# A change to a kernel

A Trainium2 kernel in raw Bass. Each change is traced through the code before it is run; then its result is given, and at the end why.

## The kernel

This version passes the check below. Parts that the changes do not touch are left out, as marked.

~~~python
from contextlib import ExitStack
import concourse.bass as bass
from concourse import mybir
F32 = mybir.dt.float32
F32R = mybir.dt.float32r
BF16 = mybir.dt.bfloat16
I32 = mybir.dt.int32
U32 = mybir.dt.uint32
ALU = mybir.AluOpType
ACT = mybir.ActivationFunctionType
AX = mybir.AxisListType
P = 128
EPS = 1e-5
NEG = -1e30
CAP = 40.0
def lm_tower(nc, ids, W0, w1_tok, wqkv0, wproj0, bproj0, router_w, router_b, expert_w, gate_up_b,
# ... lines 17 to 19 left out
    D = out.shape[1]
    B = 2
    TB = NT // B
    T = TB * P
    KT = KD // P
    KC = D // P
    H, HD = 16, 16
    G = H // 4
    NG = B * G
    NE = router_w.shape[2]
    HC = w1.shape[1]
    QC = T // 512
    CW = 4 * HD
    KR = 6 * HD
    Q_PARTS, K_PARTS = (0, 0, 0, 1, 1, 2), (0, 1, 2, 0, 1, 0)
    STRIPS = [(qc, i, 512 - P * max(0, i - 4 * qc)) for qc in range(QC) for i in range(4 * qc + 4)]
    NC_ = T // 512
    NS = len(STRIPS)
    UNITS = [(m, pair) for m in range(NS) for pair in range(2)]
    NU = len(UNITS)
    LAST = {qc: max(m for m, s in enumerate(STRIPS) if s[0] == qc) for qc in range(QC)}
    scratch = nc.dram_tensor("qk_parts", (2, 2, 3, B * D, T), BF16, kind="Internal").ap()
    with ExitStack() as ctx:
        semaphores = []
        def sem(name):
            semaphores.append(ctx.enter_context(nc.semaphore(name)))
            return semaphores[-1]
# ... lines 47 to 49 left out
        def sb(name, shape, dt=F32, scope=ctx):
            return scope.enter_context(nc.sbuf_tensor(name, shape, dt))
        ps = ctx.enter_context(nc.psum_tensor("ps", [P, 8, 512], F32))
# ... lines 53 to 68 left out
        ident = sb("ident", [P, P])
        identb = sb("identb", [P, P], BF16)
        mask_qk = sb("mask_qk", [P, P], BF16)
# ... lines 72 to 89 left out
        def embed_phase():
            with ExitStack() as scope:
# ... lines 92 to 191 left out
                def _(pe):
                    pe.wait_ge(const_made, 1 + 9)
                    pe.wait_ge(w_in["tok"], 1 + 16)
                    with pe.Fori(0, B) as b:
                        for t in range(TB + 1):
                            if t < TB:
                                pe.wait_ge(gathered[t], 16 * (b + 1))
                                pe.wait_ge(rows_Tc, 1 + TB * b + max(t - 1, 0))
                                for k in range(KT):
                                    last = nc.tensor.transpose(ps[:, t % 2, k * P:(k + 1) * P],
                                                               rows[:, t, k * P:(k + 1) * P], ident[:])
                                last.then_inc(rows_T, 1)
                            if t >= 1:
                                pe.wait_ge(rows_Tc, 1 + TB * b + t)
                                pe.wait_ge(h_ready, 1 + TB * b + max(t - 2, 0))
                                for k in range(KT):
                                    last = nc.tensor.matmul(ps[:, 2 + (t - 1) % 2, 0:D],
# ... lines 209 to 212 left out
                    for n in range(len(W_BLOCKS) // 4):
                        if n >= 4:
                            pe.wait_ge(wT_lo, 1 + n - 3)
                        for i in range(4):
                            kind, r, c = W_BLOCKS[4 * n + i]
                            src = (sgn_w1 if kind == "w1" else sgn_w2)[:, r, c * P:(c + 1) * P]
                            last = nc.tensor.transpose(ps[:, 4 + n % 4, i * P:(i + 1) * P], src, ident[:])
# ... lines 220 to 263 left out
        def ln_tensor(pe, n):
            for c in range(NC_):
                pe.wait_ge(xn_done, 1 + TB * n + 4 * c + 4)
                for k in range(KC):
                    for i in range(4):
                        last = nc.tensor.transpose(ps[:, KC * c + k, i * P:(i + 1) * P],
# ... lines 270 to 276 left out
        def qkv_phase(layer, v_all):
            with ExitStack() as scope:
                xT = sb(f"xT{layer}", [P, KC, T], scope=scope)
                splits = sb(f"splits{layer}", [P, 2, 3, 512], BF16, scope=scope)
                rest = sb(f"rest{layer}", [P, 2, 512], scope=scope)
# ... lines 282 to 285 left out
                def _(dve):
                    with dve.Fori(0, B) as b:
# ... lines 288 to 290 left out
                        for u in range(NF):
# ... lines 292 to 298 left out
                            nc.vector.tensor_tensor(splits[:, u % 2, 2, :], rest[:, u % 2, :], splits[:, u % 2, 1, :],
                                                    ALU.subtract).then_inc(qk_lo, 1)
                @block.scalar
                def _(act):
                    with act.Fori(0, B) as b:
# ... lines 304 to 307 left out
                        for u in range(NF):
                            act.wait_ge(qk_ps, 1 + NF * m + u + 1)
                            act.wait_ge(qk_out[u % 2], 1 + 16 * (NF // 2 * m + u // 2))
                            nc.scalar.activation(splits[:, u % 2, 0, :], ps[:, 4 + u % 2, :], ACT.Copy,
                                                 scale=factor(u)).then_inc(qk_hi, 1)
                        for t in range(TB):
                            act.wait_ge(v_ps, 1 + TB * m + t + 1)
                            plain(act)
                            nc.scalar.activation(v_all[:, bass.ds(b * G, G), t, :],
# ... lines 317 to 319 left out
                def _(pe):
                    if layer == 0:
                        pe.wait_ge(w_in["qkv0"], 1 + 16)
                    else:
                        pe.wait_ge(w_in["rest"], 1 + 16 * 10)
                    with pe.Fori(0, B) as b:
# ... lines 326 to 330 left out
                        for u in range(NF):
                            qk, f, c = u // 4, u // 2 % 2, u % 2
                            pe.wait_ge(qk_r, 1 + NF * m + max(u - 1, 0))
                            for k in range(KC):
                                last = nc.tensor.matmul(ps[:, 4 + u % 2, :],
# ... lines 336 to 338 left out
                            last.then_inc(qk_ps, 1)
                        for t in range(TB):
                            pe.wait_ge(v_done, 1 + TB * m + max(t - 1, 0))
                            for k in range(KC):
                                last = nc.tensor.matmul(ps[:, 6 + t % 2, 0:D], xT[:, k, t * P:(t + 1) * P],
                                                        wqkv_sb[layer][:, k, 2 * D:3 * D],
                                                        start=(k == 0), stop=(k == KC - 1))
                            last.then_inc(v_ps, 1)
                @block.sync
                def _(sp):
                    with sp.Fori(0, B) as b:
                        m = b + B * layer
                        for u in range(NF):
                            qk, f, c = u // 4, u // 2 % 2, u % 2
                            sp.wait_ge(qk_lo, 1 + NF * m + u + 1)
                            dst = scratch[layer, qk, :, bass.ds(b * D + f * P, P), c * 512:(c + 1) * 512]
                            sp.dma_start(dst.rearrange("r p t -> p r t"),
                                         splits[:, u % 2, :, :]).then_inc(qk_out[u % 2], 16)
                    for x in range(2):
                        sp.wait_ge(qk_out[x], 1 + 16 * NF // 2 * B * (layer + 1))
                if layer == 0:
                    @block.gpsimd
                    def _(pool):
                        pool.wait_ge(w_in["rest"], 1 + 16 * 10)
                        with pool.Fori(0, B) as b:
                            pool.wait_ge(xn_done, 1 + TB * (b + 1))
                            for t in range(TB):
# ... lines 366 to 372 stand in the diff
            for qk, parts in ((0, Q_PARTS), (1, K_PARTS)):
                for r, part in enumerate(parts):
                    src = scratch[layer, qk, part, bass.ds(it * CW, CW), :]
                    sp.dma_start(stacks[r * HD:(r + 1) * HD, i, qk, :, :],
                                 src.rearrange("(j d) t -> d j t", d=HD)).then_inc(stack_in[layer][i], 16)
# ... lines 378 to 388 stand in the diff
            diag = i >= 4 * qc
            q0 = qc * 512 + 512 - cols
            last = nc.tensor.matmul(dst[:, 0:cols], stack[0:rows_, 1, j, i * P:(i + 1) * P],
                                    stack[0:rows_, 0, j, q0:q0 + cols], start=True, stop=not diag)
            if diag:
                last = nc.tensor.matmul(dst[:, 0:P], identb[:], mask_kq[:], start=False, stop=True)
            return last
        def pe_values(pe, n, m, bank, vg, probs, NP):
            qc, i, cols = STRIPS[m]
            if m == 0:
                pe.wait_ge(vg_ready, 1 + n + 1)
            if i == 0:
                pe.wait_ge(oT_done, 1 + QC * n + qc)
            for j in range(4):
                u = 2 * m + j // 2
                last = nc.tensor.matmul(ps[32 * j:32 * j + 32, bank, 512 - cols:512], vg[:, i, j, :],
                                        probs[:, u % NP, j % 2, 0:cols], start=(i == 0), stop=(m == LAST[qc]))
            last.then_inc(pv_done, 1)
        def act_sums(act, n, qc, bank, oT):
            act.wait_ge(pv_done, 1 + NS * n + LAST[qc] + 1)
            act.wait_ge(o_ps, 1 + QC * n + qc)
            nc.scalar.activation(oT[:], ps[:, bank, :], ACT.Copy).then_inc(oT_done, 1)
        def pe_token_major(pe, n, qc, bank, oT):
            pe.wait_ge(oT_done, 1 + QC * n + qc + 1)
            pe.wait_ge(attn_done, 1 + QC * n + qc)
            for i in range(4):
                last = nc.tensor.transpose(ps[:, bank, i * P:(i + 1) * P], oT[:, i * P:(i + 1) * P], ident[:])
            last.then_inc(o_ps, 1)
        def dve_norm(dve, layer, n, it, qc, bank, dsum, rden, attn):
            o = ps[:, bank, :].rearrange("p (i j c) -> p i j c", i=4, j=4)
            dve.wait_ge(o_ps, 1 + QC * n + qc + 1)
            nc.vector.tensor_scalar(dsum[:], o[:, :, :, HD], 1e-9 if layer == 0 else 0.0, None,
                                    ALU.add).then_inc(dsum_done, 1)
            dve.wait_ge(dsum_done, 1 + QC * n + qc + 1)
            nc.vector.reciprocal(rden[:], dsum[:]).then_inc(rden_done, 1)
            dve.wait_ge(rden_done, 1 + QC * n + qc + 1)
            nc.vector.tensor_tensor(
                attn[:, qc * 4:qc * 4 + 4, bass.ds(it * CW, CW)].rearrange("p i (j d) -> p i j d", j=4), o[:, :, :, 0:HD],
# ... lines 427 to 433 stand in the diff
        SQ = ["act" if u % 8 == 1 else "pool" for u in range(NU)]
        CAPPED = [u % 4 != 3 for u in range(NU)]
        def count(flags, u=NU - 1):
# ... lines 437 to 552 stand in the diff
            with ExitStack() as scope:
                attnT = sb(f"attnT{layer}", [P, 2, KC, 512], scope=scope)
                block = scope.enter_context(nc.Block())
                NQ = NT // 4
                @block.tensor
                def _(pe):
                    for n in range(NQ + 1):
                        if n < NQ:
                            for k in range(KC):
                                pe.wait_ge(at_done, 1 + KC * (NQ * layer + max(n - 1, 0)))
                                for i in range(4):
                                    b, t = n * 4 // TB, n * 4 % TB + i
                                    src = attn[:, t, b * D + k * P:b * D + (k + 1) * P]
                                    last = nc.tensor.transpose(ps[:, KC * (n % 2) + k, i * P:(i + 1) * P], src, ident[:])
                                last.then_inc(at_ps, 1)
                        if n >= 1:
                            pe.wait_ge(at_done, 1 + KC * (NQ * layer + n))
                            for i in range(4):
                                t = (n - 1) * 4 + i
                                pe.wait_ge(proj_done, 1 + NT * layer + max(t - 3, 0))
                                for k in range(KC):
                                    last = nc.tensor.matmul(ps[:, 4 + t % 4, 0:D],
                                                            attnT[:, (n - 1) % 2, k, i * P:(i + 1) * P],
                                                            wproj_sb[layer][:, k, :], start=(k == 0), stop=(k == KC - 1))
                                last.then_inc(proj_ps, 1)
# ... lines 578 to 586 left out
                def _(dve):
                    for t in range(NT):
                        dve.wait_ge(proj_ps, 1 + NT * layer + t + 1)
                        nc.vector.tensor_tensor(h[:, t, :], h[:, t, :], ps[:, 4 + t % 4, 0:D],
                                                ALU.add).then_inc(proj_done, 1)
        rw_split, r_ps, r_step, top_done, cw_exp, cw_done, cwT_ps, cwT_done, db_ps, db_done = (
            sem(n) for n in ("rw_split", "r_ps", "r_step", "top_done", "cw_exp", "cw_done", "cwT_ps", "cwT_done",
                             "db_ps", "db_done"))
        gu_ps, sig_done, up_done, g_done, ga_done, a_done, ah_done, al_done, dn_ps, dn_done = (
            sem(n) for n in ("gu_ps", "sig_done", "up_done", "g_done", "ga_done", "a_done", "ah_done", "al_done",
                             "dn_ps", "dn_done"))
        wh_done, wl_done = sem("wh_done"), sem("wl_done")
        ew_in = [sem("ew_in0"), sem("ew_in1")]
# ... lines 600 to 602 left out
        def products(dst, lhs, rhs, n_k, stop=True):
            terms = [(k, a, b) for k in range(n_k) for a, b in ((0, 0), (1, 0), (0, 1))]
            for n, (k, a, b) in enumerate(terms):
                last = nc.tensor.matmul(dst, lhs(a, k), rhs(b, k), start=(n == 0), stop=(n == len(terms) - 1))
            return last
        def experts_phase():
            with ExitStack() as scope:
# ... lines 610 to 655 left out
                def _(dve):
# ... lines 657 to 663 left out
                    def step(ins, k):
                        ins.then_inc(r_step, 1)
                        dve.wait_ge(r_step, 1 + k)
# ... lines 667 to 731 left out
                def _(act):
# ... lines 733 to 737 left out
                    with act.Fori(0, NE // 2) as e2:
                        for par in range(2):
                            e = 2 * e2 + par
                            act.wait_ge(ew_in[par], 1 + 16 * (e2 + 1))
                            act.wait_ge(dn_ps, 1 + 4 * NCH * e - (4 * NCH if par else 0))
                            nc.scalar.activation(w_hl[0][:, par, :], raw[:, par, :], ACT.Copy).then_inc(wh_done, 1)
                            for c in range(NCH):
                                for hc in range(2):
# ... lines 746 to 749 left out
                                    nc.scalar.activation(sig[:, hc, :], ps[:, 2 * hc, :], ACT.Sigmoid,
                                                         bias=sgb_sb[:, e, hc:hc + 1], scale=1.702).then_inc(sig_done, 1)
# ... lines 752 to 756 left out
                def _(pe):
                    with pe.Fori(0, B) as b:
# ... lines 759 to 766 left out
                    for t in range(NT + 1):
                        if t < NT:
                            pe.wait_ge(cwT_done, 1 + max(t - 1, 0))
                            nc.tensor.transpose(ps[0:NE, 5 + t % 2, 0:P], cw[:, t, :], ident[:]).then_inc(cwT_ps, 1)
# ... lines 771 to 776 left out
                    with pe.Fori(0, NE // 2) as e2:
                        for par in range(2):
                            e = 2 * e2 + par
                            pe.wait_ge(wh_done, 1 + e + 1)
                            pe.wait_ge(wl_done, 1 + 1 + e + 1)
                            for c in range(NCH + 1):
                                n = NCH * e + c
                                if c < NCH:
                                    for hc in range(2):
                                        pe.wait_ge(g_done, 1 + 2 * NCH * e + max(2 * c + hc - 1, 0))
                                        for gu in range(2):
                                            f = gu * 2 * P + hc * P
                                            last = products(ps[:, 2 * hc + gu, :],
                                                            lambda x, k: guw[x][:, par, k, f:f + P],
                                                            lambda x, k: x_hl[x][:, k, c * 512:(c + 1) * 512], KC)
                                        last.then_inc(gu_ps, 1)
                                if c >= 1:
                                    pe.wait_ge(al_done, 1 + 2 * n)
                                    for t in range(4):
                                        pe.wait_ge(dn_done, 1 + 4 * NCH * e + max(4 * (c - 2) + t + 1, 0))
                                        products(ps[:, 4 + t, 0:D],
                                                 lambda x, k: a_hl[x][:, (c - 1) % 2, k, t * P:(t + 1) * P],
                                                 lambda x, k: dnw[x][:, par, k, :], 2).then_inc(dn_ps, 1)
        MAXES = [(j, t, k0, min(512, (t + 1) * P - k0)) for t in range(TB) for j in range(4)
                 for k0 in range(0, (t + 1) * P, 512)]
        NM = len(MAXES)
        M_END = 19
        def maxes_after(u):
            return range(NM * min(u, M_END) // M_END, NM * min(u + 1, M_END) // M_END)
        am_ps, am_done, am_all, mT_ps, m_step, m_out = (
            sem(n) for n in ("am_ps", "am_done", "am_all", "mT_ps", "m_step", "m_out"))
# ... lines 808 to 816 stand in the diff
                mx1 = sb("mx1", [P, 4, TB], scope=scope)
                mx2 = sb("mx2", [P, 4, TB], scope=scope)
# ... lines 819 to 831 stand in the diff
                        sp.wait_ge(m_step, 1 + 4 * (n + 1))
                        for x in range(3):
                            sp.dma_start(stacks[KR + x:KR + x + 1, i, 0, :, :].rearrange("o j (t q) -> o (j t) q", q=P),
                                         m_parts[:, x, :]).then_inc(m_out, 16)
                    sp.wait_ge(ones_done, 1 + 1)
# ... lines 837 to 919 stand in the diff
                            dve.wait_ge(am_ps, 1 + NM * n + w + 1)
                            if w == 0:
                                dve.wait_ge(mT_ps, 1 + n)
# ... lines 923 to 929 stand in the diff
                        dve.wait_ge(mT_ps, 1 + n + 1)
                        dve.wait_ge(m_out, 1 + 48 * n)
                        src = ps[0:4 * TB, 7, 0:P]
                        nc.vector.tensor_scalar(m_parts[:, 0, :], src, -1.0, None, ALU.mult).then_inc(m_step, 1)
                        dve.wait_ge(m_step, 1 + 4 * n + 1)
                        nc.vector.scalar_tensor_tensor(m_rest[:], src, -1.0, m_parts[:, 0, :], ALU.mult,
                                                       ALU.subtract).then_inc(m_step, 1)
                        dve.wait_ge(m_step, 1 + 4 * n + 2)
                        nc.vector.tensor_copy(m_parts[:, 1, :], m_rest[:]).then_inc(m_step, 1)
                        dve.wait_ge(m_step, 1 + 4 * n + 3)
                        nc.vector.tensor_tensor(m_parts[:, 2, :], m_rest[:], m_parts[:, 1, :],
                                                ALU.subtract).then_inc(m_step, 1)
# ... lines 942 to 969 stand in the diff
        def mlp_phase():
            with ExitStack() as scope:
                x_hl = [sb(f"mlp_x{n}", [P, KC, T], F32R, scope=scope) for n in range(2)]
                hid = sb("hid", [P, 4, 512], scope=scope)
                hT = [sb(f"hT{n}", [P, 2, HC, 512], F32R, scope=scope) for n in range(2)]
                block = scope.enter_context(nc.Block())
                @block.vector
                def _(dve):
                    with dve.Fori(0, B) as b:
                        ln_vector(dve, b + 3 * B, b)
                        dve.wait_ge(hid_ps, 1 + HC * NC_ * b)
                        ln_low_parts(dve, b + 3 * B, lambda k, c: x_hl[0][:, k, c * 512:(c + 1) * 512],
                                     lambda k, c: x_hl[1][:, k, c * 512:(c + 1) * 512])
                        for c in range(NC_ + 1):
# ... lines 984 to 990 left out
                            if c >= 1:
                                for t in range(4):
# ... lines 993 to 995 left out
                                    nc.vector.tensor_tensor(h[:, w, :], h[:, w, :], ps[:, 6 + t % 2, 0:D],
                                                            ALU.add).then_inc(mo_done, 1)
                @block.gpsimd
                def _(pool):
                    with pool.Fori(0, B) as b:
                        pool.wait_ge(xn_done, 1 + TB * (b + 3 * B + 1))
                        for t in range(TB):
                            nc.gpsimd.tensor_tensor(h[:, b * TB + t, :], h[:, b * TB + t, :], b2_sb[:],
                                                    ALU.add).then_inc(b2_done, 1)
                @block.scalar
                def _(act):
                    with act.Fori(0, B) as b:
# ... lines 1008 to 1020 left out
                def _(pe):
                    with pe.Fori(0, B) as b:
# ... lines 1023 to 1066 left out
        for layer in range(2):
            with ExitStack() as scope:
                v_all = sb(f"v_all{layer}", [P, NG, TB, CW], scope=scope)
                stacks = sb(f"stacks{layer}", [P, 3 if layer else 2, 2, 4, T], BF16, scope=scope)
                attn = sb(f"attn{layer}", [P, TB, B * D], scope=scope)
# ... lines 1072 to 1081 left out
def kernel(**inputs):
# ... lines 1083 to 1086 left out
    D = 256
# ... lines 1088 to 1124 left out
~~~

## The check

Each version is built for the chip and then run in the instruction-level simulator with its race detector on. The run must end, and the outputs must be finite and agree with the reference within bounds. A version can fail by a data race, a semaphore race, a deadlock, NaN or inf, wrong values, a read of memory that it has not written, or a refusal by the build. The simulator fills memory that was never written with NaN and refuses most reads of bytes that still belong to an earlier tile.

## Change 1, to the kernel above

~~~diff
--- before.py
+++ after.py
@@ -366,7 +366,7 @@
                                 nc.gpsimd.tensor_tensor(h[:, b * TB + t, :], h[:, b * TB + t, :], bproj_sb[:],
                                                         ALU.add).then_inc(res_bias, 1)
         stack_in = [[sem(f"stack_in{n}{i}") for i in range(3)] for n in range(2)]
-        stack_free, vg_made, vg_ready, vg_free = sem("stack_free"), sem("vg_made"), sem("vg_ready"), sem("vg_free")
+        vg_made, vg_ready = sem("vg_made"), sem("vg_ready")
         pv_done, oT_done, o_ps, dsum_done, rden_done, attn_done = (
             sem(n) for n in ("pv_done", "oT_done", "o_ps", "dsum_done", "rden_done", "attn_done"))
         def load_stack(sp, layer, it, i, stacks):
@@ -378,11 +378,10 @@
         def make_vg(pool, layer, vg):
             nc.gpsimd.memset(vg[:], 0.0).then_inc(vg_made, 1)
             pool.wait_ge(vg_made, 1 + 2 * layer + 1)
-            nc.gpsimd.memset(vg[:, :, :, HD:HD + 1], 1.0).then_inc(vg_made, 1)
+            nc.gpsimd.memset(vg[:, :, :, :, HD:HD + 1], 1.0).then_inc(vg_made, 1)
             pool.wait_ge(vg_made, 1 + 2 * layer + 2)
-        def copy_values(pool, n, it, vg, v_all):
-            pool.wait_ge(vg_free, 1 + n)
-            nc.gpsimd.tensor_copy(vg[:, :, :, 0:HD],
+        def copy_values(it, i, vg, v_all):
+            nc.gpsimd.tensor_copy(vg[:, i, :, :, 0:HD],
                                   v_all[:, it, :, :].rearrange("p t (j d) -> p t j d", j=4)).then_inc(vg_ready, 1)
         def pe_scores(dst, stack, m, j, rows_):
             qc, i, cols = STRIPS[m]
@@ -427,7 +426,25 @@
                 rden[:].rearrange("p i (j o) -> p i j o", o=1).to_broadcast((P, 4, 4, HD)),
                 ALU.mult).then_inc(attn_done, 1)
         def turn(step, lag, after):
-            return [qc for qc in range(QC - 1) if step == 2 * LAST[qc] + 1 + lag + after]
+            return [qc for qc in range(QC) if step == 2 * LAST[qc] + 1 + lag + after]
+        def reach(n):
+            return 1 + (max(n, 0) if isinstance(n, int) else n)
+        def over_groups(eng, per, tail, step):
+            def rest(it, rnd, i, last):
+                for s in range(tail, NU):
+                    step(it, rnd, i, s)
+                for s in range(tail):
+                    if not last:
+                        step(it + 1, rnd + (i + 1) // per, (i + 1) % per, s)
+                    step(it, rnd, i, NU + s)
+            for s in range(tail):
+                step(0, 0, 0, s)
+            rounds = (NG - 1) // per
+            with eng.Fori(0, rounds) as rnd:
+                for i in range(per):
+                    rest(per * rnd + i, rnd, i, False)
+            for it in range(per * rounds, NG):
+                rest(it, it // per, it % per, it == NG - 1)
         sc_ps, cap_done, e_done, ln_done, mx_done = (
             sem(n) for n in ("sc_ps", "cap_done", "e_done", "ln_done", "mx_done"))
         sq_done = {e: sem(f"sq_{e}") for e in ("pool", "dve", "act")}
@@ -437,116 +454,114 @@
             return sum(1 for x in flags[:u + 1] if x)
         def softplus_attention(v_all, stacks, attn):
             LAG, NP, NX = 6, 6, 4
+            TAIL = LAG + 3
             with ExitStack() as scope:
                 probs = sb("soft_probs", [P, NP, 2, 512], scope=scope)
                 soft = sb("soft", [P, NX, 2, 512], scope=scope)
-                vg = sb("vg0", [P, TB, 4, 32], scope=scope)
+                vg = sb("vg0", [P, 2, TB, 4, 32], scope=scope)
                 oT = sb("oT0", [P, 512], scope=scope)
                 dsum = sb("dsum0", [P, 4, 4], scope=scope)
                 rden = sb("rden0", [P, 4, 4], scope=scope)
                 block = scope.enter_context(nc.Block())
                 @block.sync
                 def _(sp):
-                    with sp.Fori(0, NG // 2) as i2:
-                        for par in range(2):
-                            it = 2 * i2 + par
-                            sp.wait_ge(stack_free, 1 + it + 1)
-                            load_stack(sp, 0, it, par, stacks)
+                    for i in range(2):
+                        load_stack(sp, 0, i, i, stacks)
+                    with sp.Fori(0, NG // 2 - 1) as rnd:
+                        for i in range(2):
+                            sp.wait_ge(sc_ps, 1 + NU * (2 * rnd + i + 1))
+                            load_stack(sp, 0, 2 * rnd + i + 2, i, stacks)
                 @block.tensor
                 def _(pe):
-                    pe.sem_inc(stack_free, 2)
-                    with pe.Fori(0, NG // 2) as i2:
-                        for par in range(2):
-                            it = 2 * i2 + par
-                            pe.wait_ge(stack_in[0][par], 1 + 16 * 12 * (i2 + 1))
-                            for step in range(NU + LAG):
-                                if step < NU:
-                                    u = step
-                                    m, pair = UNITS[u]
-                                    pe.wait_ge(mx_done, 1 + NU * it + u + 1)
-                                    for jj in range(2):
-                                        last = pe_scores(ps[:, 2 * (u % 3) + jj, :], stacks[:, par], m,
-                                                         2 * pair + jj, KR)
-                                    last.then_inc(sc_ps, 1)
-                                v = step - LAG
-                                if v >= 0 and v % 2 == 1:
-                                    for e in ("pool", "dve", "act"):
-                                        if e in SQ[v - 1:v + 1]:
-                                            own = [x == e for x in SQ]
-                                            pe.wait_ge(sq_done[e], 1 + count(own) * it + count(own, v))
-                                    pe_values(pe, it, v // 2, 6, vg, probs, NP)
-                                for qc in turn(step, LAG, 2):
-                                    pe_token_major(pe, it, qc, 7, oT)
-                            pe_token_major(pe, it, QC - 1, 7, oT)
-                            pe.sem_inc(stack_free, 1)
-                            pe.sem_inc(vg_free, 1)
+                    def step(it, rnd, i, s):
+                        if s == 0:
+                            pe.wait_ge(stack_in[0][i], 1 + 16 * 12 * (rnd + 1))
+                        if s < NU:
+                            m, pair = UNITS[s]
+                            pe.wait_ge(mx_done, reach(NU * it + s - 2))
+                            for jj in range(2):
+                                last = pe_scores(ps[:, 2 * (s % 3) + jj, :], stacks[:, i], m, 2 * pair + jj, KR)
+                            last.then_inc(sc_ps, 1)
+                        v = s - LAG
+                        if 0 <= v < NU and v % 2 == 1:
+                            for e in ("pool", "dve", "act"):
+                                if e in SQ[v - 1:v + 1]:
+                                    own = [x == e for x in SQ]
+                                    pe.wait_ge(sq_done[e], 1 + count(own) * it + count(own, v))
+                            pe_values(pe, it, v // 2, 6, vg[:, i], probs, NP)
+                        for qc in turn(s, LAG, 2):
+                            pe_token_major(pe, it, qc, 7, oT)
+                    over_groups(pe, 2, TAIL, step)
                 @block.scalar
                 def _(act):
                     act.preload_act_table_set("natural_log_exp_and_others")
-                    with act.Fori(0, NG) as it:
-                        for u in range(NU):
-                            cols = STRIPS[UNITS[u][0]][2]
-                            x = soft[:, u % NX, :, 0:cols]
-                            if CAPPED[u]:
-                                act.wait_ge(cap_done, 1 + count(CAPPED) * it + count(CAPPED, u))
+                    def step(it, rnd, i, s):
+                        if s < NU:
+                            cols = STRIPS[UNITS[s][0]][2]
+                            x = soft[:, s % NX, :, 0:cols]
+                            if CAPPED[s]:
+                                act.wait_ge(cap_done, 1 + count(CAPPED) * it + count(CAPPED, s))
                             else:
-                                act.wait_ge(sc_ps, 1 + NU * it + u + 1)
-                                act.wait_ge(mx_done, 1 + 3 + NU * it + max(u - NX + 1, 0))
-                                nc.scalar.activation(x, ps[:, 2 * (u % 3):2 * (u % 3) + 2, 0:cols],
+                                act.wait_ge(sc_ps, 1 + NU * it + s + 1)
+                                act.wait_ge(mx_done, reach(NU * it + s - NX + 1))
+                                nc.scalar.activation(x, ps[:, 2 * (s % 3):2 * (s % 3) + 2, 0:cols],
                                                      ACT.Abs).then_inc(abs_done, 1)
                                 own = [not y for y in CAPPED]
-                                act.wait_ge(abs_done, 1 + count(own) * it + count(own, u))
-                            nc.scalar.activation(x, x, ACT.Exp, scale=1.0 if CAPPED[u] else -1.0).then_inc(e_done, 1)
-                            act.wait_ge(e_done, 1 + NU * it + u + 1)
+                                act.wait_ge(abs_done, 1 + count(own) * it + count(own, s))
+                            nc.scalar.activation(x, x, ACT.Exp, scale=1.0 if CAPPED[s] else -1.0).then_inc(e_done, 1)
+                            act.wait_ge(e_done, 1 + NU * it + s + 1)
                             nc.scalar.activation(x, x, ACT.Ln, bias=1.0).then_inc(ln_done, 1)
-                            if u >= 2 and SQ[u - 2] == "act":
-                                pr = probs[:, (u - 2) % NP, :, 0:STRIPS[UNITS[u - 2][0]][2]]
-                                act.wait_ge(mx_done, 1 + 3 + NU * it + u - 1)
-                                nc.scalar.activation(pr, pr, ACT.Square).then_inc(sq_done["act"], 1)
-                            for qc in turn(u, LAG, 0):
-                                act_sums(act, it, qc, 6, oT)
-                        act_sums(act, it, QC - 1, 6, oT)
+                        v = s - 2
+                        if 0 <= v < NU and SQ[v] == "act":
+                            pr = probs[:, v % NP, :, 0:STRIPS[UNITS[v][0]][2]]
+                            act.wait_ge(mx_done, 1 + NU * it + v + 1)
+                            nc.scalar.activation(pr, pr, ACT.Square).then_inc(sq_done["act"], 1)
+                        for qc in turn(s, LAG, 0):
+                            act_sums(act, it, qc, 6, oT)
+                    over_groups(act, 1, TAIL, step)
                 @block.vector
                 def _(dve):
-                    dve.sem_inc(mx_done, 3)
-                    with dve.Fori(0, NG) as it:
-                        for u in range(NU + 1):
-                            if u < NU and CAPPED[u]:
-                                cols = STRIPS[UNITS[u][0]][2]
-                                dve.wait_ge(sc_ps, 1 + NU * it + u + 1)
-                                dve.wait_ge(mx_done, 1 + 3 + NU * it + max(u - NX + 1, 0))
-                                nc.vector.tensor_scalar(soft[:, u % NX, :, 0:cols],
-                                                        ps[:, 2 * (u % 3):2 * (u % 3) + 2, 0:cols],
-                                                        CAP, None, ALU.min).then_inc(cap_done, 1)
-                            if u >= 1:
-                                v = u - 1
-                                cols = STRIPS[UNITS[v][0]][2]
-                                pr = probs[:, v % NP, :, 0:cols]
-                                sc = ps[:, 2 * (v % 3):2 * (v % 3) + 2, 0:cols]
-                                x = soft[:, v % NX, :, 0:cols]
-                                dve.wait_ge(ln_done, 1 + NU * it + v + 1)
-                                dve.wait_ge(pv_done, 1 + NS * it + max(v // 2 - NP // 2 + 1, 0))
-                                if CAPPED[v]:
-                                    nc.vector.tensor_tensor(pr, sc, x, ALU.max).then_inc(mx_done, 1)
-                                else:
-                                    nc.vector.scalar_tensor_tensor(pr, sc, 0.0, x, ALU.max,
-                                                                   ALU.add).then_inc(mx_done, 1)
-                                if SQ[v] == "dve":
-                                    dve.wait_ge(mx_done, 1 + 3 + NU * it + v + 1)
-                                    nc.vector.tensor_tensor(pr, pr, pr, ALU.mult).then_inc(sq_done["dve"], 1)
-                            for qc in turn(u, LAG, 3):
-                                dve_norm(dve, 0, it, it, qc, 7, dsum, rden, attn)
-                        dve_norm(dve, 0, it, it, QC - 1, 7, dsum, rden, attn)
+                    def step(it, rnd, i, s):
+                        if s < NU and CAPPED[s]:
+                            cols = STRIPS[UNITS[s][0]][2]
+                            dve.wait_ge(sc_ps, 1 + NU * it + s + 1)
+                            dve.wait_ge(mx_done, reach(NU * it + s - NX + 1))
+                            nc.vector.tensor_scalar(soft[:, s % NX, :, 0:cols],
+                                                    ps[:, 2 * (s % 3):2 * (s % 3) + 2, 0:cols],
+                                                    CAP, None, ALU.min).then_inc(cap_done, 1)
+                        v = s - 1
+                        if 0 <= v < NU:
+                            cols = STRIPS[UNITS[v][0]][2]
+                            pr = probs[:, v % NP, :, 0:cols]
+                            sc = ps[:, 2 * (v % 3):2 * (v % 3) + 2, 0:cols]
+                            x = soft[:, v % NX, :, 0:cols]
+                            dve.wait_ge(ln_done, 1 + NU * it + v + 1)
+                            dve.wait_ge(pv_done, reach(NS * it + v // 2 - NP // 2 + 1))
+                            if CAPPED[v]:
+                                nc.vector.tensor_tensor(pr, sc, x, ALU.max).then_inc(mx_done, 1)
+                            else:
+                                nc.vector.scalar_tensor_tensor(pr, sc, 0.0, x, ALU.max,
+                                                               ALU.add).then_inc(mx_done, 1)
+                            if SQ[v] == "dve":
+                                dve.wait_ge(mx_done, 1 + NU * it + v + 1)
+                                nc.vector.tensor_tensor(pr, pr, pr, ALU.mult).then_inc(sq_done["dve"], 1)
+                        for qc in turn(s, LAG, 3):
+                            dve_norm(dve, 0, it, it, qc, 7, dsum, rden, attn)
+                    over_groups(dve, 1, TAIL + 1, step)
                 @block.gpsimd
                 def _(pool):
                     make_vg(pool, 0, vg)
-                    with pool.Fori(0, NG) as it:
-                        copy_values(pool, it, it, vg, v_all)
-                        for v in range(NU):
-                            if SQ[v] == "pool":
-                                pr = probs[:, v % NP, :, 0:STRIPS[UNITS[v][0]][2]]
-                                pool.wait_ge(mx_done, 1 + 3 + NU * it + v + 1)
-                                nc.gpsimd.tensor_tensor(pr, pr, pr, ALU.mult).then_inc(sq_done["pool"], 1)
+                    for i in range(2):
+                        copy_values(i, i, vg, v_all)
+                    def step(it, rnd, i, s):
+                        if s < NU and SQ[s] == "pool":
+                            pr = probs[:, s % NP, :, 0:STRIPS[UNITS[s][0]][2]]
+                            pool.wait_ge(mx_done, 1 + NU * it + s + 1)
+                            nc.gpsimd.tensor_tensor(pr, pr, pr, ALU.mult).then_inc(sq_done["pool"], 1)
+                        if s == NU + LAG and not (isinstance(it, int) and it >= NG - 2):
+                            pool.wait_ge(pv_done, 1 + NS * (it + 1))
+                            copy_values(it + 2, i, vg, v_all)
+                    over_groups(pool, 2, TAIL, step)
         abs_done = sem("abs_done")
         at_ps, at_done, proj_ps, proj_done = sem("at_ps"), sem("at_done"), sem("proj_ps"), sem("proj_done")
         def proj_phase(layer, attn):
@@ -808,9 +823,10 @@
         sb_ps, p_done, ones_done = sem("sb_ps"), sem("p_done"), sem("ones_done")
         def softmax_attention(v_all, stacks, attn):
             LAG, NP = 4, 6
+            TAIL = LAG + 3
             with ExitStack() as scope:
                 probs = sb("probs", [P, NP, 2, 512], scope=scope)
-                vg = sb("vg1", [P, TB, 4, 32], scope=scope)
+                vg = sb("vg1", [P, 3, TB, 4, 32], scope=scope)
                 oT = sb("oT1", [P, 512], scope=scope)
                 dsum = sb("dsum1", [P, 4, 4], scope=scope)
                 rden = sb("rden1", [P, 4, 4], scope=scope)
@@ -819,13 +835,8 @@
                 m_rest = sb("m_rest", [4 * TB, P], scope=scope)
                 m_parts = sb("m_parts", [4 * TB, 3, P], BF16, scope=scope)
                 block = scope.enter_context(nc.Block())
-                def triples(eng, body):
-                    full = (NG - 1) // 3
-                    with eng.Fori(0, full) as i3:
-                        for i in range(3):
-                            body(3 * i3 + i, i3, i)
-                    for it in range(3 * full, NG):
-                        body(it, it // 3, it % 3)
+                def last(it):
+                    return isinstance(it, int) and it == NG - 1
                 @block.sync
                 def _(sp):
                     def send_maxima(n, i):
@@ -837,83 +848,74 @@
                     for i in range(3):
                         load_stack(sp, 1, i, i, stacks)
                     send_maxima(0, 0)
-                    for it in range(NG - 3):
+                    for it in range(NG - 1):
                         send_maxima(it + 1, (it + 1) % 3)
-                        sp.wait_ge(stack_free, 1 + 2 + NG + it + 1)
-                        load_stack(sp, 1, it + 3, it % 3, stacks)
-                    for it in range(NG - 3, NG - 1):
-                        send_maxima(it + 1, (it + 1) % 3)
-                def pe_maxes(pe, n, i, units):
-                    for w in units:
-                        j, t, k0, keys = MAXES[w]
-                        diag = k0 + keys == (t + 1) * P
-                        pe.wait_ge(am_done, 1 + NM * n + w + 1)
-                        bank = 4 + w % 2
-                        last = nc.tensor.matmul(ps[:, bank, 0:keys], stacks[0:KR, i, 0, j, t * P:(t + 1) * P],
-                                                stacks[0:KR, i, 1, j, k0:k0 + keys], start=True, stop=not diag)
-                        if diag:
-                            last = nc.tensor.matmul(ps[:, bank, keys - P:keys], identb[:], mask_qk[:],
-                                                    start=False, stop=True)
-                        last.then_inc(am_ps, 1)
-                def pe_max_rows(pe, n, outputs):
-                    pe.wait_ge(am_all, 1 + n + 1)
-                    pe.wait_ge(attn_done, 1 + outputs)
-                    nc.tensor.transpose(ps[0:4 * TB, 7, 0:P], mx1[:].rearrange("p j t -> p (j t)"),
-                                        ident[:]).then_inc(mT_ps, 1)
+                        if it + 3 < NG:
+                            sp.wait_ge(sb_ps, 1 + NU * (it + 1))
+                            load_stack(sp, 1, it + 3, it % 3, stacks)
                 @block.tensor
                 def _(pe):
+                    def maxes(n, i, units):
+                        for w in units:
+                            j, t, k0, keys = MAXES[w]
+                            diag = k0 + keys == (t + 1) * P
+                            pe.wait_ge(am_done, reach(NM * n + w - 1))
+                            bank = 4 + w % 2
+                            scores = nc.tensor.matmul(ps[:, bank, 0:keys], stacks[0:KR, i, 0, j, t * P:(t + 1) * P],
+                                                      stacks[0:KR, i, 1, j, k0:k0 + keys], start=True, stop=not diag)
+                            if diag:
+                                scores = nc.tensor.matmul(ps[:, bank, keys - P:keys], identb[:], mask_qk[:],
+                                                          start=False, stop=True)
+                            scores.then_inc(am_ps, 1)
+                    def max_rows(n):
+                        pe.wait_ge(am_all, 1 + n + 1)
+                        pe.wait_ge(attn_done, 1 + QC * NG + (QC * n - 1 if not isinstance(n, int) or n else 0))
+                        nc.tensor.transpose(ps[0:4 * TB, 7, 0:P], mx1[:].rearrange("p j t -> p (j t)"),
+                                            ident[:]).then_inc(mT_ps, 1)
                     pe.wait_ge(stack_in[1][0], 1 + 16 * 12)
-                    pe_maxes(pe, 0, 0, range(NM))
-                    pe_max_rows(pe, 0, QC * NG)
-                    def group(it, i3, i):
+                    maxes(0, 0, range(NM))
+                    max_rows(0)
+                    def step(it, rnd, i, s):
                         n = NG + it
-                        last_group = isinstance(it, int) and it == NG - 1
-                        pe.wait_ge(m_out, 1 + 48 * (it + 1))
-                        for step in range(NU + LAG):
-                            if step < NU:
-                                u = step
-                                m, pair = UNITS[u]
-                                pe.wait_ge(p_done, 1 + NU * it + u + 1)
-                                for jj in range(2):
-                                    last = pe_scores(ps[:, 2 * (u % 2) + jj, :], stacks[:, i], m,
-                                                     2 * pair + jj, KR + 3)
-                                last.then_inc(sb_ps, 1)
-                                if not last_group:
-                                    if u == 0:
-                                        pe.wait_ge(stack_in[1][(i + 1) % 3], 1 + 16 * 12 * (i3 + 1 + (i == 2)))
-                                    pe_maxes(pe, it + 1, (i + 1) % 3, maxes_after(u))
-                            v = step - LAG
-                            if v >= 0 and v % 2 == 1:
-                                pe.wait_ge(p_done, 1 + 2 + NU * it + v + 1)
-                                pe_values(pe, n, v // 2, 6, vg, probs, NP)
-                            for qc in turn(step, LAG, 2):
-                                pe_token_major(pe, n, qc, 7, oT)
-                            if step == M_END + 1 and not last_group:
-                                pe_max_rows(pe, it + 1, QC * n + 1)
-                        if not last_group:
-                            pe.wait_ge(m_step, 1 + 4 * (it + 2))
-                        pe_token_major(pe, n, QC - 1, 7, oT)
-                        pe.sem_inc(stack_free, 1)
-                        pe.sem_inc(vg_free, 1)
-                    triples(pe, group)
+                        if s == 0:
+                            pe.wait_ge(m_out, 1 + 48 * (it + 1))
+                        if s < NU:
+                            m, pair = UNITS[s]
+                            pe.wait_ge(p_done, reach(NU * it + s - 1))
+                            for jj in range(2):
+                                scores = pe_scores(ps[:, 2 * (s % 2) + jj, :], stacks[:, i], m, 2 * pair + jj, KR + 3)
+                            scores.then_inc(sb_ps, 1)
+                            if not last(it):
+                                if s == 0:
+                                    pe.wait_ge(stack_in[1][(i + 1) % 3], 1 + 16 * 12 * (rnd + (i + 1) // 3 + 1))
+                                maxes(it + 1, (i + 1) % 3, maxes_after(s))
+                        v = s - LAG
+                        if 0 <= v < NU and v % 2 == 1:
+                            pe.wait_ge(p_done, 1 + NU * it + v + 1)
+                            pe_values(pe, n, v // 2, 6, vg[:, i], probs, NP)
+                        for qc in turn(s, LAG, 2):
+                            if qc == QC - 1 and not last(it):
+                                pe.wait_ge(m_step, 1 + 4 * (it + 2))
+                            pe_token_major(pe, n, qc, 7, oT)
+                        if s == M_END + 1 and not last(it):
+                            max_rows(it + 1)
+                    over_groups(pe, 3, TAIL, step)
                 @block.scalar
                 def _(act):
-                    act.sem_inc(p_done, 2)
-                    with act.Fori(0, NG) as it:
+                    def step(it, rnd, i, s):
                         n = NG + it
-                        for u in range(NU):
-                            cols = STRIPS[UNITS[u][0]][2]
-                            act.wait_ge(sb_ps, 1 + NU * it + u + 1)
-                            act.wait_ge(pv_done, 1 + NS * n + max(u // 2 - NP // 2 + 1, 0))
-                            nc.scalar.activation(probs[:, u % NP, :, 0:cols],
-                                                 ps[:, 2 * (u % 2):2 * (u % 2) + 2, 0:cols],
+                        if s < NU:
+                            cols = STRIPS[UNITS[s][0]][2]
+                            act.wait_ge(sb_ps, 1 + NU * it + s + 1)
+                            act.wait_ge(pv_done, 1 + NS * n + s // 2 - NP // 2 + 1)
+                            nc.scalar.activation(probs[:, s % NP, :, 0:cols],
+                                                 ps[:, 2 * (s % 2):2 * (s % 2) + 2, 0:cols],
                                                  ACT.Exp).then_inc(p_done, 1)
-                            for qc in turn(u, LAG, 0):
-                                act_sums(act, n, qc, 6, oT)
-                        act_sums(act, n, QC - 1, 6, oT)
+                        for qc in turn(s, LAG, 0):
+                            act_sums(act, n, qc, 6, oT)
+                    over_groups(act, 1, TAIL, step)
                 @block.vector
                 def _(dve):
-                    dve.sem_inc(am_done, 2)
                     def maxes(n, units):
                         for w in units:
                             j, t, k0, keys = MAXES[w]
@@ -923,7 +925,7 @@
                             dst = (mx2 if k0 else mx1)[:, j, t:t + 1]
                             nc.vector.reduce_max(dst, ps[:, 4 + w % 2, 0:keys], AX.X).then_inc(am_done, 1)
                     def join(n):
-                        dve.wait_ge(am_done, 1 + 2 + NM * (n + 1))
+                        dve.wait_ge(am_done, 1 + NM * (n + 1))
                         nc.vector.tensor_tensor(mx1[:, :, 4:TB], mx1[:, :, 4:TB], mx2[:, :, 4:TB],
                                                 ALU.max).then_inc(am_all, 1)
                     def parts(n):
@@ -942,28 +944,25 @@
                     maxes(0, range(NM))
                     join(0)
                     parts(0)
-                    def group(it, more):
+                    def step(it, rnd, i, s):
                         n = NG + it
-                        for u in range(NU):
-                            if more:
-                                maxes(it + 1, maxes_after(u))
-                            for qc in turn(u, LAG, 3):
-                                dve_norm(dve, 1, n, it, qc, 7, dsum, rden, attn)
-                            if more and u == M_END:
+                        if s < NU and not last(it):
+                            maxes(it + 1, maxes_after(s))
+                            if s == M_END:
                                 join(it + 1)
-                            if more and u == M_END + 1:
+                            if s == M_END + 1:
                                 parts(it + 1)
-                        dve_norm(dve, 1, n, it, QC - 1, 7, dsum, rden, attn)
-                    with dve.Fori(0, NG - 1) as it:
-                        group(it, True)
-                    group(NG - 1, False)
+                        for qc in turn(s, LAG, 3):
+                            dve_norm(dve, 1, n, it, qc, 7, dsum, rden, attn)
+                    over_groups(dve, 1, TAIL + 1, step)
                 @block.gpsimd
                 def _(pool):
                     nc.gpsimd.memset(stacks[KR:KR + 3, :, 1, :, :], 1.0).then_inc(ones_done, 1)
                     pool.wait_ge(ones_done, 1 + 1)
                     make_vg(pool, 1, vg)
-                    with pool.Fori(0, NG) as it:
-                        copy_values(pool, NG + it, it, vg, v_all)
+                    for it in range(NG):
+                        pool.wait_ge(pv_done, 1 + NS * (NG + max(it - 2, 0)))
+                        copy_values(it, it % 3, vg, v_all)
         hid_ps, hid_f, hid_hi, hid_lo, mo_ps, mo_done, b2_done, stored = (
             sem(n) for n in ("hid_ps", "hid_f", "hid_hi", "hid_lo", "mo_ps", "mo_done", "b2_done", "stored"))
         HB_ = (0, 1, 4, 5)
~~~

### Trace

1. Hunks in order.
   - Semaphores `stack_free` and `vg_free` go.
   - `make_vg` and `copy_values` take a slot dimension on `vg`.
   - `turn` covers every qc; new helpers `reach` and `over_groups` overlap the tail of one group with the head of the next.
   - Layer 0 (`softplus_attention`): `vg` has 2 slots; all five engines use `step`; the preset `mx_done` +3 is gone. Banks: scores 0-5, values 6, token-major 7.
   - Layer 1 (`softmax_attention`): `vg` has 3 slots; `triples` becomes `over_groups` plus `last(it)`; presets on `p_done` and `am_done` go; the SP reload waits on `sb_ps`. Banks: scores 0-3, maxima 4-5, values 6, bank 7 shared with `mT`.

2. Sizes. `mx1[:, :, 4:TB]` and the name's 1024 suggest TB=8, T=1024, QC=2. G=4, so NG=8. STRIPS has 4+8=12 entries: NS=12, NU=24, LAST={0:3, 1:11}. MAXES has 4·(4·1+4·2)=48 entries: NM=48. The bases `1 +` mean each semaphore is taken to start at 1.

3. `turn` within the tails. Layer 0, LAG=6, TAIL=9: qc=1 falls at s=29 (act), 31 (pe), 32 (dve). The last steps are 32, 32 and, with TAIL+1, 33. Layer 1, LAG=4, TAIL=7: 27, 29, 30 against 30, 30, 31. Every qc=1 turn is reached once.

4. `vg` operands. `vg[:, :, :, :, HD:HD+1]` has free dims 2 (or 3), 8, 4, 1, which fit four step/count pairs, and `vg[:, i, :, :, 0:HD]` has 8, 4, 16, matching the rearranged `v_all`. Growth is 4 KiB in layer 0 and 8 KiB in layer 1 per partition; the total cannot be formed. GpSimd touches SBUF only.

5. Does layer 0 score traffic lose an order with the preset gone? The old wait `1 + NU*it + u + 1` included 3 preset counts, so it meant u-2 real ones; `reach(NU*it + s - 2)` is the same. Group 1, s=0: bank pair 0 was last used by unit 21, and 24-2=22 finished units includes it. For `soft`, s=0 reuses slot 0 from unit 20, needing 21=24-3. Closed. The symbolic `reach` cannot go negative, since with rnd=0 only s≥tail or it+1≥1 occurs.

6. Are increments still in order across overlapped groups? DVE index 0 runs (it+1,0), with v=-1, then (it,24), with v=23; index 1 runs (it+1,1), with v=0. So `mx_done` counts in order. On PE, unit pair 23 of `it` is at s=29 (index 5) and pair 1 of it+1 at s=7 (index 7), so bank 6 gets whole groups; `pe.wait_ge(oT_done, 1 + QC * n + qc)` holds the new group until ACT has copied the old one at index 5.

7. Does the layer 0 overlap deadlock? DVE (it+1,5), v=4, waits `pv_done` 12(it+1), which PE gives at (it,29) in index 5. Before that PE at (it+1,5) needs only 24(it+1)+3 `mx_done`, through v=2. DVE's v=2 needs strip 10, given by PE at index 3. Pool finished u=23 before the tail. PE index 7 needs pool u=0 and act u=1, done at indices 0 and 3. No cycle.

8. Layer 0 reloads. SP waits `sc_ps, 1 + NU * (2 * rnd + i + 1)`, all scores of the group held in slot i, then loads group +2. PE's `stack_in` wait 1+192·(rnd+1) matches the load count, and tail groups use it//2=3. Pool's refill waits `pv_done, 1 + NS * (it + 1)`, ending all reads of that slot. Rounds are (8-1)//2=3, so `it` 0..5 is symbolic and refills 2..7; 6 and 7 are ints and skip. Eight `vg_ready` counts, as layer 1 expects.

9. Layer 1 scores and values. `reach(NU*it + s - 1)` covers two bank pairs. The ACT wait `1 + NS*n + s//2 - 2` at it=0, s=0 is 95, already met by 96 layer 0 strips. Slot s=0 of a later group needs strip 9 of its predecessor, count 12n-2. Ordered. `vg` refills from it=3 wait until layer 1 group it-3 has finished; three slots agree.

10. Bank 7 in layer 1. `max_rows(it+1)` at (it,20) waits `attn_done` 1+16+2(it+1)-1, meaning qc 0 of `it` is normalised (DVE s=14). The qc=1 token-major at s=29 waits `m_step, 1 + 4*(it+2)`, so `parts` has read `mT`. Ordered.

11. `last(it)` on each engine. It is `isinstance(it, int) and it == NG - 1`, so a loop expression always gives False. On PE per=3: rounds=(8-1)//3=2, symbolic `it` 0..5, and the heads reached there are groups 1..6. Group 7's head comes from the Python call with it=6, so step(7, ...) holds an int, and `last` is True. PE issues no maxima beyond group 7.

12. The same on DVE: `over_groups(dve, 1, TAIL + 1, step)` gives rounds=(8-1)//1=7, so the `Fori` runs rnd 0..6. In its body `rest(per * rnd + i, rnd, i, False)` calls `step(it + 1, ...)` for s=0..7. At rnd=6 that head is group 7, yet `it` is an expression, so `not last(it)` is True.

13. Following it: `maxes(it + 1, maxes_after(s))` then has n=8. `maxes_after(0)` is range(0, 48//19)=range(0,2), not empty. The body runs `dve.wait_ge(am_ps, 1 + NM * n + w + 1)` with n=8, w=0: 1+384+1=386. Could some increment provide it? `am_ps` is incremented only in PE's `maxes`, 48 times for groups 0..7: 384, ending at 385. The value 386 is never reached.

14. What waits behind it? DVE stops at the head of group 7, before (6,24) onward, so `dve_norm` for group 6 qc=1, at s=30, never runs. PE's token-major for group 7 qc=0 waits on that `attn_done` and stops too. The old code had `with dve.Fori(0, NG - 1)` calling `group(it, True)` for 0..6 and `group(NG - 1, False)` for 7, so no such wait existed.

15. SP at the end: `for it in range(NG - 1)` sends maxima 1..7 and reloads only while it+3<8. Nothing further there.

16. Forecast: the orderings traced in layer 0 and in layer 1 up to group 6 hold. The DVE wait for a ninth group of maxima is certain on every schedule, since the loop emits one body for all seven trips and `last` is decided while it is built. The kernel should hang near the end of layer 1's attention.

Verdict before the run: it deadlocks (chance of passing: 3 in 100).

### Result

The version deadlocked.

~~~text
DeadlockException: Deadlock detected!
simulate(): machine quiescent with 40 timeline(s) still parked — deadlock:
  core 0 I-8705: parked on SemWait { wait: SyncWait { sync_type: semaphore, id: 158, ant_name: Some("attn_done"), wait_mode: sem_ge_imm, wait_value: Some(31), wait_reg: None }, receive_overhead_ns: 29 }
  core 0 I-9023: parked on SemWait { wait: SyncWait { sync_type: semaphore, id: 202, ant_name: Some("sb_ps"), wait_mode: sem_ge_imm, wait_value: Some(184), wait_reg: None }, receive_overhead_ns: 4 }
  core 0 I-9377: parked on SemWait { wait: SyncWait { sync_type: semaphore, id: 196, ant_name: Some("am_ps"), wait_mode: sem_ge_reg, wait_value:
~~~

## Trying a fix

Steps 12 to 14 found this fault. The register wait on `am_ps`, its value cut off, is likely DVE's for 386. `attn_done` 31 is PE's group 7, qc=0 wait (1+2·15), and `sb_ps` 184 is ACT's unit 14 (1+168+15), behind PE.

~~~diff
--- before.py
+++ after.py
@@ -440,5 +440,5 @@
             for s in range(tail):
                 step(0, 0, 0, s)
-            rounds = (NG - 1) // per
+            rounds = (NG - 2) // per
             with eng.Fori(0, rounds) as rnd:
                 for i in range(per):
~~~

With per=1 the loop makes 6 trips, so heads 1..6 are symbolic and group 7's head comes from it=6 as an int; `last` is then True. For per 2 and 3 the rounds stay 3 and 2. One more group is unrolled on ACT and DVE in both layers, with the order of steps unchanged. The remaining risk is a fault in group 7's tail or the switch to later phases that the hang hid. Chance of passing: 90 in 100.

The patched version passed the check.

The pass confirms that the ninth group of maxima was the fault and that group 7's tail hid no other in the simulator; the patched version was not run on a chip. The patch cures the fault. It gives up no overlap, since each engine keeps the order of its steps and only group 6's round leaves the `Fori` on ACT and DVE; the rounds for per 2 and 3 do not change. The printed code shows no other place to mend.

## Why change 1 failed

A Python test such as `isinstance(it, int)` is answered once, while the body of the `Fori` is built, so in a `Fori` of several trips, for such a guard to see the last group, the trip that issues that group's head has to lie outside the loop. The rule comes from the code. Before the change, `group(it, True)` and `group(NG - 1, False)` passed the answer in as `more`. A chip would hang too, since PE's increments raise `am_ps` no further than 385 and DVE waits for 386 (not run).

The trace in hindsight. The forecast was right, and for the real cause: steps 12 to 14 decided it, and they hold when recounted.

Step 1 is false in "all five engines use `step`": in layer 0 four do, since sync keeps its own `Fori` with `load_stack`. Nothing rested on it.

Step 2 took T=1024 from the kernel's name and `mx1[:, :, 4:TB]`, a guess because the shapes are left out; the printed wait values agree with NU=24 and QC=2. The patched version's pass bears out in the simulator the orderings closed in steps 5 to 10.

To carry over. When a loop is software-pipelined so that one trip issues the next group's head, check which trip first issues the last group: a guard that tests for a Python int is False inside a dynamic loop of several trips. Count what the guarded waits then ask for against all the increments.
